# A change to a kernel

A Trainium2 kernel in raw Bass. Each change is traced through the code before it is run; then its result is given, and at the end why.

## The inputs

The reference program's inputs, by name, type and shape:

~~~text
x: float32 [8, 256, 512]
ctx_2048: float32 [8, 256, 512]
g_xattn: float32 [1]
g_ffn: float32 [1]
L0_xattn_time_decay: float32 [512]
L0_xattn_time_first: float32 [512]
L0_ffn_Wg: float32 [512, 4]
L0_ffn_bg: float32 [4]
L0_ffn_W1: float32 [4, 512, 2048]
L0_ffn_W2: float32 [4, 2048, 512]
~~~

## The kernel

This version passes the check below. Parts that the changes do not touch are left out, as marked.

~~~python
from contextlib import ExitStack
import math
import numpy as np
import concourse.bass as bass
from concourse import mybir
P = 128
BATCH, SEQ, D = 8, 256, 512
N = BATCH * SEQ
E, H, TOPK = 4, 2048, 2
CAP = N // E
TT = N // P
CT = D // P
HT = H // P
ST = CAP // P
SPT = SEQ // P
GROUPS = (1, 2, 2, 2, 1)
NG = len(GROUPS)
FIRST = tuple(SPT * sum(GROUPS[:g]) for g in range(NG + 1))
UNITS = NG * CT
UN = 2 * SEQ
RING = 8
SHIFT = 7.5
DIGIT = 3
LANES = 1 << DIGIT
ROUNDS = 10
Q = P // (E * LANES)
HB = 4
WARM = 12
FAR = 10000.0
EPS = 1e-5
START = 4
U_LEAST = -62.0
ALU = mybir.AluOpType
ACT = mybir.ActivationFunctionType
AX = mybir.AxisListType
# ... lines 36 to 40 left out
RMAX = bass.bass_isa.ReduceOp.max
C_ID, C_TRI, C_GRP, C_IOTA, C_TOK, C_TIE, C_RESET, C_ONE, C_LANE = 0, 128, 256, 384, 512, 528, 544, 672, 680
C_ALL = C_LANE + ROUNDS
def shift(r):
    return DIGIT * (ROUNDS - 1 - r)
def tiles_of(g):
    return range(FIRST[g], FIRST[g + 1])
def runs(a, b):
    cuts = [a] + [t for t in range(a + 1, b) if t % RING == 0] + [b]
    return list(zip(cuts[:-1], cuts[1:]))
def group_of(tile):
    return max(g for g in range(NG) if FIRST[g] <= tile)
def stats_in(step):
    if step < 0:
        return [t for g in range(2) for t in tiles_of(g)]
    found = []
    for g in range(2, NG):
        last = CT * (g - 1)
        for k, t in enumerate(tiles_of(g)):
            if last - len(tiles_of(g)) + 1 + k == step:
                found.append(t)
    return found
def moments_in(step):
    return [g for g in range(1, NG) if CT * (g - 1) == step]
def rows_in(step):
    if step < 0:
        return list(tiles_of(0))
    g = step // CT + 1
    if g >= NG:
        return []
    tiles = list(tiles_of(g))
    half = (len(tiles) + 1) // 2
    at = step % CT - (1 if g > 1 else 0)
    return tiles[half * at:half * (at + 1)] if 0 <= at < 2 else []
def rows_out(step):
    g = step // CT - 1
    if g < 0:
        return []
    k = step % CT
    tiles = tiles_of(g)
    return [tiles[k]] if k < len(tiles) else []
def constant_table():
# ... lines 83 to 86 left out
    t[:, C_ONE:C_ONE + LANES] = np.tile(np.eye(LANES), (P // LANES, 1))
# ... lines 88 to 94 left out
def program(nc, x, ctx_in, g_xattn, g_ffn, time_decay, time_first, wg, bg, w1, w2, consts, out):
    xn2_table = nc.dram_tensor("xn2_table", (N, D), F32, kind="Internal").ap()
# ... lines 97 to 104 left out
    with stack:
        def sb(name, shape, dt=F32):
            return stack.enter_context(nc.sbuf_tensor(name, shape, dt))
        def sem(name):
            return stack.enter_context(nc.semaphore(name))
# ... lines 110 to 119 left out
        wg_raw = sb("wg_raw", [P, CT, E])
        wg_mean = sb("wg_mean", [P, E])
        bg_b = sb("bg_b", [P, E])
        gates = sb("gates", [P, 2])
        tgate = sb("tgate", [P, 2])
        td = sb("td", [P, 2, CT])
        chan = sb("chan", [P, 7, CT])
        r2_all = sb("r2_all", [P, TT])
        def part(home, at, dims, dt=F32):
            cols = math.prod(dims)
            words = cols * (2 if dt in (F16, BF16) else 4) // 4
            v = home[:, at[0]:at[0] + words]
            at[0] += words
            v = v if dt == F32 else v.bitcast(dt)
            if len(dims) == 2:
                return v.rearrange("p (a b) -> p a b", a=dims[0])
            if len(dims) == 3:
                return v.rearrange("p (a b c) -> p a b c", a=dims[0], b=dims[1])
            return v
        x_sb = rows[:, :].rearrange("p (t d) -> p t d", t=TT)
        w2_raw = rows[:, :].rearrange("p (t d) -> p t d", t=HT)
        at = [0]
        c_sb = part(early, at, (RING, D))
        ek = part(early, at, (RING, D))
        assert at[0] <= 8 * 1024
        at = [0]
        w1_hi = part(early, at, (CT, H), F16)
        w1_lo = part(early, at, (CT, H), F16)
        assert at[0] <= 8 * 1024
        at = [0]
        mv = part(arena, at, (RING, D))
        decay = part(arena, at, (CT, 2 * UN))
        den = part(arena, at, (2, UN))
        num = part(arena, at, (2, UN))
        rden = part(arena, at, (2, UN))
        y_a = part(arena, at, (2, UN))
        x1t = part(arena, at, (2, CT, UN))
        xn2 = part(arena, at, (RING, D))
        state = part(arena, at, (2, 2 * UN + 8))
        assert at[0] <= 23 * 1024
        at = [0]
        prob_x = part(arena, at, (TT // Q, P))
        scratch = part(arena, at, (TT // Q * P,), BF16)
        beats = part(arena, at, (TT, E * E))
        ties = part(arena, at, (TT, E * E))
        tot = part(arena, at, (2 * E * TT,))
        inc = part(arena, at, (2 * E * TT,))
        pre = part(arena, at, (2 * E * TT,))
        at = [0]
        w2_hi = part(arena, at, (HT, D), F16)
        w2_lo = part(arena, at, (HT, D), F16)
        h_hi = part(arena, at, (HT, CAP), F16)
        h_lo = part(arena, at, (HT, CAP), F16)
        tok = part(arena, at, (ST, D))
        tok_hi = part(arena, at, (CT, CAP), F16)
        tok_lo = part(arena, at, (CT, CAP), F16)
        h_f = part(arena, at, (HB, CAP))
        y_c = part(arena, at, (2, D))
        assert at[0] <= 23 * 1024
        spent = h_f[:, :, :].rearrange("p a c -> p (a c)").bitcast(BF16).rearrange("p (a c) -> p a c", a=2)
        hot = part(arena, at, (TT, P), F16)
        assert at[0] <= 24 * 1024
        bn1 = sb("bn1", [P, TT, 6])
        mv1 = sb("mv1", [P, TT, 2])
        var1 = sb("var1", [P, TT])
        r1 = sb("r1", [P, TT])
        nb1 = sb("nb1", [P, TT])
        sum2 = sb("sum2", [P, TT])
        neg2 = sb("neg2", [P, TT])
        sq2 = sb("sq2", [P, TT])
        var2 = sb("var2", [P, TT])
        square = sb("square", [P, D], BF16)
        bn2 = sb("bn2", [P, SPT * GROUPS[-1], 6])
        mv2 = sb("mv2", [P, SPT * GROUPS[-1], 2])
        mhalf = sb("mhalf", [P, TT])
        lg = sb("lg", [P, TT, E])
        assigned = sb("assigned", [P, TT, E])
        lmax = sb("lmax", [P, TT])
        psum_r = sb("psum_r", [P, TT])
        prob = sb("prob", [P, TT, E])
        pex = sb("pex", [P, TT, E])
        cand = sb("cand", [P, 2], I32)
        base = sb("base", [P, 2], I32)
        nxt = sb("nxt", [P, 2], I32)
        digit = sb("digit", [P, 2], I32)
        cnt = sb("cnt", [P, 2])
        spot = sb("spot", [P, LANES], F16)
        reached = sb("reached", [P, LANES])
        steps_up = sb("steps_up", [P, 2])
        group16 = sb("group16", [P, P], F16)
        kept = sb("kept", [P, 2, ST])
        flags = sb("flags", [P, 2, E, TT], BF16)
        pos = sb("pos", [P, 2, E, TT])
        posi = sb("posi", [P, E, TT], I32)
        slot_a = sb("slot_a", [P, E, TT], I32)
        slot_b = sb("slot_b", [P, E, TT], I32)
        in_a = sb("in_a", [P, E, TT, ST], F16)
        put = sb("put", [P, E, TT, ST * 4], F16)
        vals = sb("vals", [P, E, TT, 4], F16)
        rest = sb("rest", [P, E, TT])
        idx = sb("idx", [P, E, ST], U32)
        plist = sb("plist", [P, E, ST])
        wmax = sb("wmax", [P, 2, 4])
        wtop = sb("wtop", [P, 2])
        wall = sb("wall", [P, 2])
        wpow = sb("wpow", [P, 2])
        down = sb("down", [P, 2])
        up = sb("up", [P, 2])
        yscale = sb("yscale", [P, ST])
        ps = stack.enter_context(nc.psum_tensor("ps", [P, 8, 512], F32))
        PX, PR, PL = 4, [5, 6], 7
        PC, PW, PF, PG, PI = 7, 4, 5, 6, 4
        PH, PY, PT, PT0 = [0, 1, 6, 7], [2, 3], [4, 5], [2, 3, 4, 5]
        s_cst = sem("constants_landed")
        s_td = sem("channel_scalars_landed")
        s_wg = sem("router_landed")
        s_x = [sem(f"x_landed_{k}") for k in range(SPT + NG - 1)]
        s_c = [sem(f"ctx_landed_{k}") for k in range(NG + 1)]
        s_x1st = [sem(f"x1_stored_{g}") for g in range(NG)]
        s_xn2st = [sem(f"xn2_stored_{g}") for g in range(NG)]
        s_w1 = sem("w1_landed")
        s_w2 = sem("w2_landed")
        setup_d = sem("setup_dve")
        setup_a = sem("setup_act")
        setup_p = sem("setup_pe")
        s_decay = sem("decay_ready")
        s_mhalf = sem("mhalf_ready")
        s_bn1 = sem("bn1_done")
        s_mv1 = sem("moments1_ready")
        s_var1 = sem("var1_done")
        s_r1 = sem("r1_ready")
        s_nb = sem("shift1_ready")
        s_ek = sem("ek_rows_ready")
        s_m = sem("m_rows_ready")
        s_kv = sem("m_and_ek_transposed")
        s_xt = sem("x_transposed")
        s_scan = sem("state_scanned")
        s_fix = sem("state_starts_set")
        s_den = sem("den_ready")
        s_num = sem("num_ready")
        s_ln = sem("ln_done")
        s_r = sem("rden_ready")
        s_y = sem("y_ready")
        s_x1t = sem("x1t_ready")
        s_row = sem("x1_rows_in_psum")
        s_lgt = sem("logits_in_psum")
        s_x1 = sem("x1_rows_ready")
        s_neg2 = sem("neg2_done")
        s_sq2 = sem("squares_summed")
        s_bn2 = sem("bn2_done")
        s_mv2 = sem("moments2_ready")
        s_var2 = sem("var2_done")
        s_r2 = sem("r2_ready")
        s_xn2 = sem("xn2_ready")
        b_dve = sem("stage_b_dve")
        b_exp = sem("exp_done")
        b_shift = sem("shifted_ready")
        b_rsum = sem("softmax_sum_ready")
        b_wide = sem("wide_probs_ready")
        b_lanes = sem("lanes_filled")
        b_cand = sem("cand_ready")
        b_cnt = sem("count_ready")
        b_spot = sem("counts_placed")
        b_reached = sem("lanes_reached")
        b_lane_n = sem("lanes_counted")
        b_digit = sem("digit_ready")
        b_base = sem("base_ready")
        b_next = sem("next_base_ready")
        b_thr = sem("threshold_ready")
        b_thrall = sem("threshold_everywhere")
        b_p = sem("list_weights_steps")
        b_flags = sem("flags_ready")
        b_prefix = sem("prefix_ready")
        b_hot = sem("hot_ready")
        b_hotused = sem("hot_used")
        b_taken = sem("list_taken")
        c_tok = [sem(f"tokens_landed_{k}") for k in range(ST)]
        c_tokt = sem("tokens_transposed")
        c_tokhi = sem("token_hi_ready")
        c_toklo = sem("token_lo_ready")
        c_wtop = sem("weight_top_ready")
        c_wmaxed = sem("weight_chunks_reduced")
        c_wall = sem("weight_top_shared")
        c_topt = sem("weight_top_transposed")
        c_w2sum = sem("w2_magnitudes_summed")
        c_wpow = sem("weight_power_ready")
        c_wpow2 = sem("weight_power_bounded")
        c_wpow3 = sem("weight_power_inverted")
        c_down = sem("weight_scale_ready")
        c_w1hi = sem("w1_hi_ready")
        c_w1lo = sem("w1_lo_ready")
        c_w2hi = sem("w2_hi_ready")
        c_w2lo = sem("w2_lo_ready")
        c_h = sem("h_in_psum")
        c_gelu = sem("gelu_ready")
        c_hhi = sem("h_hi_ready")
        c_hlo = sem("h_lo_ready")
        c_y = sem("y_in_psum")
        c_yscs = sem("yscale_steps")
        c_yout = sem("y_rows_ready")
        c_add = [sem("rows_added_0"), sem("rows_added_1")]
        def start(eng, *sems):
            for x in sems:
                eng.sem_inc(x, START)
        passed = {name: sem(f"passed_{name}") for name in ("pe", "act", "pool", "dve")}
        def hold(eng, name):
            eng.sem_inc(passed[name], 1)
        def pair(u, first, last):
            both = ps[:, 2 * (u % 2):2 * (u % 2) + 2, :].rearrange("p b s -> p (b s)")
            return both[:, first:last]
        def length(u):
            return GROUPS[u // CT] * SEQ
        def starts(ap, u):
            return ap.rearrange("p (b s) -> p b s", s=SEQ)[:, :, 0:1]
        block = stack.enter_context(nc.Block())
        @block.sync
        def _(sp):
            def rows_of(v, first, last):
                return v[:, first:last, :]
            for t in range(SPT):
                sp.dma_start(x_sb[:, t:t + 1, :], rows_of(x_v, t, t + 1)).then_inc(s_x[t], 16)
            sp.dma_start(cst[:, :], consts).then_inc(s_cst, 16)
            sp.dma_start(c_sb[:, 0:SPT, :], rows_of(c_v, 0, SPT)).then_inc(s_c[0], 16)
            for g in range(1, NG):
                a, b = FIRST[g], FIRST[g + 1]
                sp.dma_start(x_sb[:, a:b, :], rows_of(x_v, a, b)).then_inc(s_x[SPT + g - 1], 16)
                if g == 1:
                    sp.dma_start(c_sb[:, a:b, :], rows_of(c_v, a, b)).then_inc(s_c[1], 16)
                    sp.dma_start(wg_raw[:, :, :], wg.rearrange("(k p) e -> p k e", p=P)).then_inc(s_wg, 16)
                    sp.dma_start(bg_b[:, :], bg.partition_broadcast(P)).then_inc(s_wg, 16)
                if g == 2:
                    sp.dma_start(c_sb[:, a:RING, :], rows_of(c_v, a, RING)).then_inc(s_c[2], 16)
            start(sp, s_w1, s_w2)
            sp.wait_ge(s_m, FIRST[3] - RING)
            sp.dma_start(c_sb[:, 0:FIRST[3] - RING, :], rows_of(c_v, RING, FIRST[3])).then_inc(s_c[3], 16)
            sp.wait_ge(s_m, FIRST[4] - RING)
            sp.dma_start(c_sb[:, FIRST[3] - RING:FIRST[4] - RING, :], rows_of(c_v, FIRST[3], FIRST[4])).then_inc(s_c[4], 16)
            sp.wait_ge(s_m, FIRST[5] - RING)
            sp.dma_start(c_sb[:, FIRST[4] - RING:FIRST[5] - RING, :], rows_of(c_v, FIRST[4], FIRST[5])).then_inc(s_c[5], 16)
            sp.dma_start(w1_raw[:, :, :], w1_v[:, 0]).then_inc(s_w1, 16)
            for g in range(NG):
                a, b = FIRST[g], FIRST[g + 1]
                sp.wait_ge(s_x1, b)
                sp.dma_start(out_v[:, a:b, :], x_sb[:, a:b, :]).then_inc(s_x1st[g], 16)
                sp.wait_ge(s_xn2, b)
                for i, j in runs(a, b):
                    sp.dma_start(xn2_v[:, i:j, :], xn2[:, i % RING:i % RING + j - i, :]).then_inc(s_xn2st[g], 16)
            for g in range(NG):
                sp.wait_ge(s_x1st[g], 16)
            sp.dma_start(w2_raw[:, :, :], w2_v[:, 0]).then_inc(s_w2, 16)
            with sp.Fori(1, E) as e:
                sp.wait_ge(c_w1hi, START + e * CT)
                sp.wait_ge(c_w1lo, START + e * CT)
                sp.dma_start(w1_raw[:, :, :], w1_v[:, bass.ds(e, 1)].rearrange("p a k h -> p (a k) h")).then_inc(s_w1, 16)
                sp.wait_ge(c_w2hi, START + e * HT)
                sp.wait_ge(c_w2lo, START + e * HT)
                sp.dma_start(w2_raw[:, :, :], w2_v[:, bass.ds(e, 1)].rearrange("p a t d -> p (a t) d")).then_inc(s_w2, 16)
        @block.tensor
        def _(pe):
            start(pe, b_prefix, c_tokt, c_h, c_y)
            def kv(u):
                g, ct = u // CT, u % CT
                if u >= 2:
                    pe.wait_ge(s_den if GROUPS[g] > 1 else s_num, u - 1)
                for i, t in enumerate(tiles_of(g)):
                    if ct == 0:
                        pe.wait_ge(s_ek, t + 1)
                    nc.tensor.transpose(pair(u, length(u) + i * P, length(u) + (i + 1) * P), ek[:, t % RING, ct * P:(ct + 1) * P], ident)
                if u >= 2:
                    pe.wait_ge(s_num, u - 1)
                for i, t in enumerate(tiles_of(g)):
                    if ct == 0:
                        pe.wait_ge(s_m, t + 1)
                    last = nc.tensor.transpose(pair(u, i * P, (i + 1) * P), mv[:, t % RING, ct * P:(ct + 1) * P], ident)
                last.then_inc(s_kv, 1)
            def xt(u):
                g, ct = u // CT, u % CT
                if u >= 1:
                    pe.wait_ge(s_x1t, u)
                for i, t in enumerate(tiles_of(g)):
                    last = nc.tensor.transpose(ps[:, PX, i * P:(i + 1) * P], x_sb[:, t, ct * P:(ct + 1) * P], ident)
                last.then_inc(s_xt, 1)
            def residual_rows(t):
                g = group_of(t)
                part_t = slice((t - FIRST[g]) * P, (t - FIRST[g] + 1) * P)
                pe.wait_ge(s_x1t, CT * (g + 1))
                if t >= 2:
                    pe.wait_ge(s_x1, t - 1)
                for k in range(CT):
                    last = nc.tensor.transpose(ps[:, PR[t % 2], k * P:(k + 1) * P], x1t[:, g % 2, k, part_t], ident)
# ... lines 410 to 433 left out
            def top_everywhere(count, m, bank):
                pe.wait_ge(c_wtop, START + count)
                nc.tensor.transpose(ps[:, bank, 0:P], wtop[:, m:m + 1].to_broadcast([P, P]), ident).then_inc(c_topt, 1)
            top_everywhere(1, 0, PW)
            pe.wait_ge(b_wide, 1)
# ... lines 439 to 455 left out
            def next_list(e):
                for t in range(TT):
                    if t % (TT // 2) == 0:
                        pe.wait_ge(b_hot, e * 2 + t // (TT // 2) + 3)
                    last = nc.tensor.matmul(ps[:, PI, 0:ST * 4], hot[:, t, :],
                                            put[:, bass.ds(e + 1, 1), t, :].rearrange("p a c -> p (a c)"),
                                            start=t == 0, stop=t == TT - 1)
                last.then_inc(b_hotused, 1)
            def tokens(done, blocks):
                for s in range(ST):
                    pe.wait_ge(c_tok[s], (done + 1) * 16)
                pe.wait_ge(b_taken, done * 2 + 2)
                for k in blocks:
                    if k >= 2:
                        pe.wait_ge(c_tokhi, START + done * CT + k - 1)
                        pe.wait_ge(c_toklo, START + done * CT + k - 1)
                    for s in range(ST):
                        last = nc.tensor.transpose(ps[:, PT[k % 2], s * P:(s + 1) * P], tok[:, s, k * P:(k + 1) * P], ident)
                    last.then_inc(c_tokt, 1)
            def keep_warm(count):
                for k in range(count):
                    nc.tensor.matmul(ps[:, PH[0], :], w1_hi[:, 0, 0:P], w1_hi[:, 0, 0:CAP], start=True, stop=True)
            def first_tokens():
                pe.wait_ge(c_w1hi, START + CT)
                keep_warm(WARM)
                pe.wait_ge(b_taken, 2)
                for s in range(ST):
                    if s > 0:
                        keep_warm(3)
                    pe.wait_ge(c_tok[s], 16)
                    for k in range(CT):
                        last = nc.tensor.transpose(ps[:, PT0[k], s * P:(s + 1) * P], tok[:, s, k * P:(k + 1) * P], ident)
                        if s == ST - 1:
                            last.then_inc(c_tokt, 1)
# ... lines 490 to 507 left out
            def down_block(e, s):
                pe.wait_ge(c_yout, START + e * ST + max(s - 1, 0))
                for t in range(HT):
                    if s == 0:
                        pe.wait_ge(c_hhi, START + e * HT + t + 1)
                        pe.wait_ge(c_hlo, START + e * HT + t + 1)
                        pe.wait_ge(c_w2hi, START + e * HT + t + 1)
                        pe.wait_ge(c_w2lo, START + e * HT + t + 1)
                    for n, (h, w) in enumerate(((h_hi, w2_hi), (h_hi, w2_lo), (h_lo, w2_hi))):
                        last = nc.tensor.matmul(ps[:, PY[s % 2], :], h[:, t, s * P:(s + 1) * P], w[:, t, :],
                                                start=t == 0 and n == 0, stop=t == HT - 1 and n == 2)
                last.then_inc(c_y, 1)
# ... lines 520 to 534 left out
        def _(act):
# ... lines 536 to 551 left out
            def set_decay(k):
                v = decay[:, k, :].rearrange("p (b s) -> p b s", s=SEQ)[:, :, 1:SEQ]
                nc.scalar.activation(v, v, ACT.Identity, bias=chan[:, 1, k:k + 1]).then_inc(s_decay, 1)
            def exp_rows(t):
                act.wait_ge(s_nb, 2 * (group_of(t) + 1))
                if t >= RING:
                    act.wait_ge(s_kv, CT * (group_of(t - RING) + 1))
                nc.scalar.activation(ek[:, t % RING, :], x_sb[:, t, :], ACT.Exp,
                                     bias=nb1[:, t:t + 1], scale=r1[:, t:t + 1]).then_inc(s_ek, 1)
            def take_rows(t):
                act.wait_ge(s_row, t + 1)
                nc.scalar.activation(x_sb[:, t, :], ps[:, PR[t % 2], :], ACT.Copy, accum_out=sum2[:, t:t + 1]).then_inc(s_x1, 1)
            def sum_squares(t):
                act.wait_ge(s_x1, t + 1)
                nc.scalar.activation(neg2[:, t:t + 1], sum2[:, t:t + 1], ACT.Copy, scale=-1.0 / D).then_inc(s_neg2, 1)
                act.wait_ge(s_neg2, t + 1)
                nc.scalar.activation(square[:, :], x_sb[:, t, :], ACT.Square, bias=neg2[:, t:t + 1],
                                     accum_out=sq2[:, t:t + 1]).then_inc(s_sq2, 1)
            def one_over_den(u):
                cols = slice(0, length(u))
                act.wait_ge(s_den, u + 1)
                if u >= 2:
                    act.wait_ge(s_y, u - 1)
                nc.scalar.activation(rden[:, u % 2, cols], den[:, u % 2, cols], ACT.Ln,
                                     scale=chan[:, 5, u % CT:u % CT + 1]).then_inc(s_ln, 1)
                act.wait_ge(s_ln, u + 1)
                nc.scalar.activation(rden[:, u % 2, cols], rden[:, u % 2, cols], ACT.Exp, scale=-1.0).then_inc(s_r, 1)
# ... lines 579 to 598 left out
            def w1_high(e):
                act.wait_ge(c_down, START + 2 * e + 1)
                for k in range(CT):
                    nc.scalar.activation(w1_hi[:, k, :], w1_raw[:, k, :], ACT.Copy, scale=down[:, 0:1]).then_inc(c_w1hi, 1)
            def w2_magnitudes(e):
                act.wait_ge(s_w2, START + (e + 1) * 16)
                act.wait_ge(c_hlo, START + e * HT)
                for k in range(CT):
                    some = w2_raw[:, k * HT // CT:(k + 1) * HT // CT, :].rearrange("p a b -> p (a b)")
                    act.wait_ge(c_w2sum, START + e * CT + max(k - 1, 0))
                    nc.scalar.activation(spent[:, k % 2, :], some, ACT.Abs, scale=1.0 / (HT * D // CT),
                                         accum_out=wmax[:, 1, k:k + 1]).then_inc(c_w2sum, 1)
            def token_high(done, blocks, bank=PT * 2):
                for k in blocks:
                    act.wait_ge(c_tokt, START + done * CT + k + 1)
                    nc.scalar.copy(tok_hi[:, k, :], ps[:, bank[k], :]).then_inc(c_tokhi, 1)
# ... lines 615 to 638 left out
                token_high(e + 1, (0, 1))
                w2_magnitudes(e + 1)
                token_high(e + 1, (2, 3))
            gelu_and_w2(E - 1)
        @block.gpsimd
        def _(pool):
            start(pool, c_wall)
            nc.gpsimd.memset(mhalf[:, :], -0.5).then_inc(s_mhalf, 1)
            pool.wait_ge(s_mhalf, 1)
            def scales1(g):
                some = slice(FIRST[g], FIRST[g + 1])
                pool.wait_ge(s_mv1, FIRST[g + 1])
                hold(pool, "pool")
                nc.gpsimd.tensor_scalar(var1[:, some], mv1[:, some, 1], EPS, None, ALU.add).then_inc(s_var1, 1)
                pool.wait_ge(s_var1, g + 1)
                nc.gpsimd.tensor_tensor(r1[:, some], var1[:, some], mhalf[:, some], ALU.pow).then_inc(s_r1, 1)
            def m_rows(t):
                if t < SPT:
                    pool.wait_ge(s_c[0], 16)
                elif t < FIRST[2]:
                    pool.wait_ge(s_c[1], 16)
                elif t < RING:
                    pool.wait_ge(s_c[2], 16)
                else:
                    pool.wait_ge(s_c[group_of(t) + 1 if t >= FIRST[3] else 3], 16)
                pool.wait_ge(s_ek, t + 1)
                hold(pool, "pool")
                nc.gpsimd.tensor_tensor(mv[:, t % RING, :], ek[:, t % RING, :], c_sb[:, t % RING, :], ALU.mult).then_inc(s_m, 1)
            def quotient(u):
                cols = slice(0, length(u))
                pool.wait_ge(s_r, u + 1)
                pool.wait_ge(s_num, u + 1)
                if u >= 2:
                    pool.wait_ge(s_x1t, u - 1)
                nc.gpsimd.tensor_tensor(y_a[:, u % 2, cols], num[:, u % 2, cols], rden[:, u % 2, cols], ALU.mult).then_inc(s_y, 1)
            def scales2(g):
                some = slice(FIRST[g], FIRST[g + 1])
                if g < NG - 1:
                    pool.wait_ge(s_sq2, FIRST[g + 1])
                    hold(pool, "pool")
                    nc.gpsimd.tensor_scalar(var2[:, some], sq2[:, some], 1.0 / D, EPS, ALU.mult, ALU.add).then_inc(s_var2, 1)
                else:
                    pool.wait_ge(s_mv2, FIRST[g + 1] - FIRST[g])
                    hold(pool, "pool")
                    nc.gpsimd.tensor_scalar(neg2[:, some], mv2[:, :, 0], -1.0, None, ALU.mult).then_inc(s_neg2, 1)
                    nc.gpsimd.tensor_scalar(var2[:, some], mv2[:, :, 1], EPS, None, ALU.add).then_inc(s_var2, 1)
                pool.wait_ge(s_var2, g + 1)
                nc.gpsimd.tensor_tensor(r2_all[:, some], var2[:, some], mhalf[:, some], ALU.pow).then_inc(s_r2, 1)
            def norm2(t):
                pool.wait_ge(s_r2, group_of(t) + 1)
                if t >= FIRST[NG - 1]:
                    pool.wait_ge(s_neg2, FIRST[NG - 1] + 1)
                if t >= RING:
                    g = group_of(t - RING)
                    pool.wait_ge(s_xn2st[g], 16 * len(runs(FIRST[g], FIRST[g + 1])))
                hold(pool, "pool")
                nc.gpsimd.tensor_scalar(xn2[:, t % RING, :], x_sb[:, t, :], neg2[:, t:t + 1], r2_all[:, t:t + 1],
                                        ALU.add, ALU.mult).then_inc(s_xn2, 1)
            scales1(0)
            for t in rows_in(-1):
                m_rows(t)
            scales1(1)
            for u in range(UNITS):
                for t in rows_in(u):
                    m_rows(t)
                before = u // CT - 2
                if before >= 0:
                    if u % CT == 0:
                        scales2(before)
                    for t in tiles_of(before)[u % CT:u % CT + 1]:
                        norm2(t)
                for g in moments_in(u):
                    if g > 1:
                        scales1(g)
                quotient(u)
            scales2(NG - 2)
            scales2(NG - 1)
            def share_top(count, m):
                pool.wait_ge(c_wtop, START + count)
                pool.wait_ge(c_wpow, START + count - 1)
                hold(pool, "pool")
                nc.gpsimd.partition_all_reduce(wall[:, m:m + 1], wtop[:, m:m + 1], P, RMAX).then_inc(c_wall, 1)
            def gather(e):
                pool.wait_ge(b_taken, 2 * e + 1)
                hold(pool, "pool")
                for s in range(ST):
                    nc.gpsimd.indirect_dma_start(tok[:, s, :], None, xn2_table,
                                                 bass.IndirectOffsetOnAxis(ap=idx[:, e, s:s + 1], axis=0),
                                                 bounds_check=N - 1, compute_op=ALU.bypass).then_inc(c_tok[s], 16)
            def scatter(e, tiles):
                for s in tiles:
                    pool.wait_ge(c_yout, START + e * ST + s + 1)
                    hold(pool, "pool")
                    nc.gpsimd.indirect_dma_start(out_rows, bass.IndirectOffsetOnAxis(ap=idx[:, e, s:s + 1], axis=0),
                                                 y_c[:, s % 2, :], None,
                                                 bounds_check=N - 1, compute_op=ALU.add).then_inc(c_add[s % 2], 16)
            def added(e):
                for n in range(2):
                    pool.wait_ge(c_add[n], (e + 1) * 16 * ST // 2)
            for t in range(FIRST[NG - 2], TT):
                norm2(t)
            for g in range(NG):
                pool.wait_ge(s_xn2st[g], 16 * len(runs(FIRST[g], FIRST[g + 1])))
                pool.wait_ge(s_x1st[g], 16)
            gather(0)
            for e in range(E - 1):
                pool.wait_ge(c_tokt, START + (e + 1) * CT)
                gather(e + 1)
                share_top(2 * e + 3, 0)
                scatter(e, [0, 1, 2])
                share_top(2 * e + 4, 1)
                scatter(e, [3])
                added(e)
            scatter(E - 1, range(ST))
            added(E - 1)
        @block.vector
        def _(dve):
            start(dve, b_flags, c_toklo, c_wtop, c_wpow, c_wpow2, c_down, c_w1lo, c_w2lo, c_hhi, c_hlo, c_yscs, c_yout)
            nc.vector.memset(ones32[:, :], 1.0 / D).then_inc(setup_d, 1)
            nc.vector.memset(decay[:, :, :].rearrange("p a b -> p (a b)"), 0.0).then_inc(setup_d, 1)
            dve.wait_ge(s_td, 16 * 4)
            nc.vector.tensor_scalar(chan[:, 2, :], td[:, 1, :], U_LEAST, None, ALU.max).then_inc(setup_d, 1)
            dve.wait_ge(setup_d, 3)
            nc.vector.tensor_scalar(chan[:, 4, :], chan[:, 2, :], 0.0, SHIFT, ALU.min, ALU.add).then_inc(setup_d, 1)
            def moments(t):
                dve.wait_ge(s_x[t if t < SPT else SPT + group_of(t) - 1], 16)
                nc.vector.bn_stats(bn1[:, t, :], x_sb[:, t, :]).then_inc(s_bn1, 1)
            def gather_moments(t):
                dve.wait_ge(s_bn1, t + 1)
                nc.vector.bn_aggr(mv1[:, t, :], bn1[:, t, :]).then_inc(s_mv1, 1)
            def shifts1(g):
                some = slice(FIRST[g], FIRST[g + 1])
                dve.wait_ge(s_r1, g + 1)
                nc.vector.tensor_tensor(nb1[:, some], mv1[:, some, 0], r1[:, some], ALU.mult).then_inc(s_nb, 1)
                dve.wait_ge(s_nb, 2 * g + 1)
                nc.vector.tensor_scalar(nb1[:, some], nb1[:, some], -1.0, -SHIFT, ALU.mult, ALU.add).then_inc(s_nb, 1)
            def scan(u):
                size = 2 * length(u)
                dve.wait_ge(s_kv, u + 1)
                if u < CT:
                    dve.wait_ge(s_decay, u + 1)
                if u >= 2:
                    dve.wait_ge(s_num, u - 1)
                nc.vector.tensor_tensor_scan(state[:, u % 2, 1:size + 1], decay[:, u % CT, 0:size], pair(u, 0, size),
                                             0.0, ALU.mult, ALU.add).then_inc(s_scan, 1)
            def set_starts(u):
                size = 2 * length(u)
                dve.wait_ge(s_scan, u + 1)
                nc.vector.tensor_copy(starts(state[:, u % 2, 0:size], u), starts(pair(u, 0, size), u)).then_inc(s_fix, 1)
            def sums(u):
                n, size, c = u % 2, length(u), chan[:, 3, u % CT:u % CT + 1]
                dve.wait_ge(s_fix, u + 1)
                if u >= 2:
                    dve.wait_ge(s_ln, u - 1)
                nc.vector.scalar_tensor_tensor(den[:, n, 0:size], state[:, n, size:2 * size], c, pair(u, size, 2 * size),
                                               ALU.mult, ALU.add).then_inc(s_den, 1)
                if u >= 2:
                    dve.wait_ge(s_y, u - 1)
                nc.vector.scalar_tensor_tensor(num[:, n, 0:size], state[:, n, 0:size], c, pair(u, 0, size),
                                               ALU.mult, ALU.add).then_inc(s_num, 1)
            def residual(u):
                g, ct, size = u // CT, u % CT, length(u)
                dve.wait_ge(s_y, u + 1)
                dve.wait_ge(s_xt, u + 1)
                if g >= 2:
                    dve.wait_ge(s_lgt, FIRST[g - 1])
                nc.vector.scalar_tensor_tensor(x1t[:, g % 2, ct, 0:size], y_a[:, u % 2, 0:size], chan[:, 6, ct:ct + 1],
                                               ps[:, PX, 0:size], ALU.mult, ALU.add).then_inc(s_x1t, 1)
            def top_chunk(k):
                dve.wait_ge(s_w1, START + 16)
                nc.vector.tensor_reduce(wmax[:, 0, k:k + 1], w1_raw[:, k, :], AX.X, ALU.max,
                                        apply_absolute_value=True).then_inc(c_wmaxed, 1)
            for g in range(2):
                for t in tiles_of(g):
                    moments(t)
                for t in tiles_of(g):
                    gather_moments(t)
                if g == 0:
                    shifts1(0)
            dve.wait_ge(setup_a, 5)
            nc.vector.tensor_scalar(chan[:, 6, :], chan[:, 5, :], tgate[:, 0:1], None, ALU.mult).then_inc(setup_d, 1)
            for u in range(UNITS):
                scan(u)
                if u == 0:
                    shifts1(1)
                for t in stats_in(u):
                    moments(t)
                set_starts(u)
                for t in stats_in(u):
                    gather_moments(t)
                if u > 0:
                    residual(u - 1)
                if u == 2:
                    dve.wait_ge(setup_p, 1)
                    nc.vector.tensor_copy(wg_mean[:, :], ps[:, PL, 0:E]).then_inc(setup_p, 1)
                    dve.wait_ge(setup_p, 2)
                    nc.vector.tensor_tensor(wg_c[:, :, :], wg_raw[:, :, :], wg_mean[:, :].unsqueeze(1).to_broadcast([P, CT, E]),
                                            ALU.subtract).then_inc(setup_d, 1)
                sums(u)
                for g in moments_in(u):
                    if g > 1:
                        shifts1(g)
            top_chunk(0)
            residual(UNITS - 1)
            nc.vector.memset(ones16[:, :], 1.0).then_inc(setup_d, 1)
            dve.wait_ge(s_cst, 16)
            nc.vector.tensor_copy(tri16[:, :], cst[:, C_TRI:C_TRI + P]).then_inc(setup_d, 1)
            nc.vector.tensor_copy(group16[:, :], cst[:, C_GRP:C_GRP + P]).then_inc(setup_d, 1)
            top_chunk(1)
            for i, t in enumerate(tiles_of(NG - 1)):
                dve.wait_ge(s_x1, t + 1)
# ... lines 850 to 855 left out
            dve.wait_ge(c_wmaxed, CT)
            nc.vector.tensor_reduce(wtop[:, 0:1], wmax[:, 0, :], AX.X, ALU.max).then_inc(c_wtop, 1)
            steps = [0]
            def step(ins, of=1):
                steps[0] += of
                ins.then_inc(b_dve, 1)
                dve.wait_ge(b_dve, steps[0])
            def over_experts(ap):
                return ap.unsqueeze(2).to_broadcast([P, TT, E])
            dve.wait_ge(s_r2, NG)
            dve.wait_ge(s_lgt, TT)
            step(nc.vector.tensor_tensor(lg[:, :, :], ps[:, PL, 0:TT * E].rearrange("p (t e) -> p t e", e=E),
                                         over_experts(r2_all[:, :]), ALU.mult))
            step(nc.vector.tensor_tensor(lg[:, :, :], lg[:, :, :], bg_b[:, :].unsqueeze(1).to_broadcast([P, TT, E]), ALU.add))
            mine = lg[:, :, :].unsqueeze(3).to_broadcast([P, TT, E, E])
# ... lines 871 to 892 left out
            def widest(count, m, bank):
                dve.wait_ge(c_topt, count)
                nc.vector.tensor_reduce(wall[:, m:m + 1], ps[:, bank, 0:P], AX.X, ALU.max).then_inc(c_wall, 1)
            def power_of(count, m):
                dve.wait_ge(c_wall, START + count)
                nc.vector.tensor_scalar(wpow[:, m:m + 1].bitcast(I32), wall[:, m:m + 1].bitcast(I32), 0x7F800000, None,
                                        ALU.bitwise_and).then_inc(c_wpow, 1)
            def bounded_power(count, m):
                dve.wait_ge(c_wpow, START + count)
                nc.vector.tensor_scalar(wpow[:, m:m + 1], wpow[:, m:m + 1], 2.0 ** -100, 0.125, ALU.max, ALU.mult).then_inc(c_wpow2, 1)
            def scales_of(count, m):
                dve.wait_ge(c_wpow2, START + count)
                nc.vector.tensor_copy(up[:, m:m + 1], wpow[:, m:m + 1]).then_inc(c_wpow3, 1)
                nc.vector.reciprocal(down[:, m:m + 1], wpow[:, m:m + 1]).then_inc(c_down, 1)
            def power_scale(count, m):
                power_of(count, m)
                bounded_power(count, m)
                scales_of(count, m)
                dve.wait_ge(c_down, START + count)
# ... lines 912 to 933 left out
            def lane(r):
                return cst[:, C_LANE + r:C_LANE + r + 1].bitcast(I32)
# ... lines 936 to 954 left out
                dve.wait_ge(b_lane_n, r + 1)
                nc.vector.tensor_scalar(reached[:, :], ps[:, PC, 0:LANES], float(CAP), None, ALU.is_ge, ALU.add,
                                        accum_out=steps_up[:, 0:1]).then_inc(b_reached, 1)
                dve.wait_ge(b_reached, r + 1)
                nc.vector.tensor_scalar(digit[:, 0:1], steps_up[:, 0:1], -1.0, float(1 << shift(r)), ALU.add, ALU.mult).then_inc(b_digit, 1)
                dve.wait_ge(b_digit, r + 1)
                if r == 0:
                    nc.vector.tensor_tensor(cand[:, 0:1], digit[:, 0:1], lane(1), ALU.bitwise_or).then_inc(b_cand, 1)
                elif r < ROUNDS - 1:
                    dve.wait_ge(b_next, r)
                    nc.vector.tensor_tensor(cand[:, 0:1], digit[:, 0:1], nxt[:, 0:1], ALU.bitwise_or).then_inc(b_cand, 1)
            dve.wait_ge(b_base, ROUNDS - 1)
            nc.vector.tensor_tensor(base[:, 0:1], base[:, 0:1], digit[:, 0:1], ALU.bitwise_or).then_inc(b_thr, 1)
            step(nc.vector.tensor_scalar(vals[:, :, :, 3], rest[:, :, :], 2048.0, None, ALU.mult))
            dve.wait_ge(b_thrall, 1)
            thr_b = ps[:, PW, 0:E * LANES].rearrange("p (e l) -> p e l", e=E)[:, :, 0:1].to_broadcast([P, E, TT])
            nc.vector.tensor_tensor(flags[:, 0], prob_e, thr_b, ALU.is_gt).then_inc(b_flags, 1)
            nc.vector.tensor_tensor(flags[:, 1], prob_e, thr_b, ALU.is_equal).then_inc(b_flags, 1)
            dve.wait_ge(b_prefix, START + 2)
            step(nc.vector.tensor_copy(tot[:, :], ps[:, PG, 0:2 * E * TT]))
            step(nc.vector.tensor_tensor_scan(inc[:, :], cst[:, C_RESET:C_RESET + 2 * E * TT], tot[:, :], 0.0, ALU.mult, ALU.add))
            step(nc.vector.tensor_tensor(pre[:, :], inc[:, :], tot[:, :], ALU.subtract))
            step(nc.vector.tensor_tensor(pre[:, :], pre[:, :], ps[:, PF, 0:2 * E * TT], ALU.add))
            pre4 = pre[:, :].rearrange("p (a e t) -> p a e t", a=2, e=E)
            above = inc[:, :].rearrange("p (a e t) -> p a e t", a=2, e=E)[:, 0, :, TT - 1:TT].to_broadcast([P, E, TT])
            step(nc.vector.tensor_tensor(pre4[:, 1], pre4[:, 1], above, ALU.add))
            step(nc.vector.scalar_tensor_tensor(pos[:, :, :, :].rearrange("p a e t -> p (a e t)"), pre[:, :], -FAR,
                                                flags[:, :, :, :].rearrange("p a e t -> p (a e t)"), ALU.add, ALU.mult))
            step(nc.vector.scalar_tensor_tensor(posi[:, :, :], pos[:, 0], FAR, pos[:, 1], ALU.add, ALU.add))
            nc.vector.tensor_scalar(slot_b[:, :, :], posi[:, :, :], P - 1, None, ALU.bitwise_and).then_inc(b_dve, 1)
            step(nc.vector.tensor_scalar(slot_a[:, :, :], posi[:, :, :], 7, None, ALU.logical_shift_right), 2)
            step(nc.vector.tensor_tensor(in_a[:, :, :, :], slot_a[:, :, :].unsqueeze(3).to_broadcast([P, E, TT, ST]),
                                         cst[:, C_IOTA:C_IOTA + ST].unsqueeze(1).unsqueeze(1).to_broadcast([P, E, TT, ST]),
                                         ALU.is_equal))
            def slots(e):
                nc.vector.tensor_tensor(put[:, e, :, :].rearrange("p t (a c) -> p t a c", a=ST),
                                        in_a[:, e].unsqueeze(3).to_broadcast([P, TT, ST, 4]),
                                        vals[:, e].unsqueeze(2).to_broadcast([P, TT, ST, 4]), ALU.mult)
                if e >= 1:
                    dve.wait_ge(b_hotused, e)
                for n in range(2):
                    half = slice(n * TT // 2, (n + 1) * TT // 2)
                    nc.vector.tensor_tensor(hot[:, half, :],
                                            cst[:, C_IOTA:C_IOTA + P].unsqueeze(1).to_broadcast([P, TT // 2, P]),
                                            slot_b[:, e, half].unsqueeze(2).to_broadcast([P, TT // 2, P]),
                                            ALU.is_equal).then_inc(b_hot, 1)
            def take_list(e):
                dve.wait_ge(b_hotused, e + 1)
                lists = ps[:, PI, 0:ST * 4].rearrange("p (a c) -> p a c", a=ST)
                nc.vector.tensor_copy(idx[:, e, :], lists[:, :, 0]).then_inc(b_taken, 1)
                nc.vector.tensor_copy(kept[:, 0, :], lists[:, :, 3]).then_inc(b_p, 1)
                dve.wait_ge(b_p, e * 2 + 1)
                nc.vector.scalar_tensor_tensor(kept[:, 1, :], kept[:, 0, :], 1.0 / 2048, lists[:, :, 2], ALU.mult, ALU.add).then_inc(b_p, 1)
                dve.wait_ge(b_p, e * 2 + 2)
                nc.vector.scalar_tensor_tensor(plist[:, e, :], kept[:, 1, :], 1.0 / 2048, lists[:, :, 1], ALU.mult, ALU.add).then_inc(b_taken, 1)
            def weight_scale(count, m, raw):
                flat = raw.rearrange("p a b -> p (a b)")
                nc.vector.tensor_reduce(wtop[:, m:m + 1], flat, AX.X, ALU.max, apply_absolute_value=True).then_inc(c_wtop, 1)
                power_scale(count, m)
            def w2_top(e):
                dve.wait_ge(c_w2sum, START + (e + 1) * CT)
                nc.vector.tensor_reduce(wtop[:, 1:2], wmax[:, 1, :], AX.X, ALU.max).then_inc(c_wtop, 1)
            def w1_low(e, parts):
                dve.wait_ge(c_w1hi, START + (e + 1) * CT)
                for q in parts:
                    some = slice(q * CAP, (q + 1) * CAP)
                    nc.vector.scalar_tensor_tensor(w1_lo[:, :, some], w1_raw[:, :, some], down[:, 0:1], w1_hi[:, :, some],
                                                   ALU.mult, ALU.subtract).then_inc(c_w1lo, 1)
            def token_low(done, blocks, bank=PT * 2):
                for k in blocks:
                    dve.wait_ge(c_tokhi, START + done * CT + k + 1)
                    nc.vector.tensor_tensor(tok_lo[:, k, :], ps[:, bank[k], :], tok_hi[:, k, :], ALU.subtract).then_inc(c_toklo, 1)
            def halves_of_h_and_w2(e, first, last):
                hold(dve, "dve")
                with dve.Fori(first, last) as g:
                    for q in range(HB):
                        at = g * HB + q
                        one = bass.ds(at, 1)
                        def row(ap):
                            return ap[:, one, :].rearrange("p a d -> p (a d)")
                        dve.wait_ge(c_w2hi, START + e * HT + at + 1)
                        nc.vector.scalar_tensor_tensor(row(w2_lo), row(w2_raw), down[:, 1:2], row(w2_hi),
                                                       ALU.mult, ALU.subtract).then_inc(c_w2lo, 1)
                        dve.wait_ge(c_gelu, START + e * HT + at + 1)
                        nc.vector.tensor_scalar(row(h_hi), h_f[:, q, :], down[:, 0:1], None, ALU.mult).then_inc(c_hhi, 1)
                        dve.wait_ge(c_hhi, START + e * HT + at + 1)
                        nc.vector.scalar_tensor_tensor(row(h_lo), h_f[:, q, :], down[:, 0:1], row(h_hi),
                                                       ALU.mult, ALU.subtract).then_inc(c_hlo, 1)
            def row_scale(e):
                nc.vector.tensor_scalar(yscale[:, :], plist[:, e, :], tgate[:, 1:2], up[:, 0:1],
                                        ALU.mult, ALU.mult).then_inc(c_yscs, 1)
                dve.wait_ge(c_yscs, START + 2 * e + 1)
                nc.vector.tensor_scalar(yscale[:, :], yscale[:, :], up[:, 1:2], None, ALU.mult).then_inc(c_yscs, 1)
                dve.wait_ge(c_yscs, START + 2 * e + 2)
            def take_y(e, s):
                dve.wait_ge(c_y, START + e * ST + s + 1)
                if e > 0 or s >= 2:
                    dve.wait_ge(c_add[s % 2], 16 * (e * (ST // 2) + s // 2))
                nc.vector.tensor_scalar(y_c[:, s % 2, :], ps[:, PY[s % 2], :], yscale[:, s:s + 1], None, ALU.mult).then_inc(c_yout, 1)
            slots(0)
            take_list(0)
            w2_top(0)
            widest(2, 1, PC)
            power_scale(2, 1)
            dve.wait_ge(c_tok[1], 16)
            w1_low(0, (0, 1))
            token_low(0, range(CT), PT0)
            w1_low(0, (2, 3))
            for e in range(E - 1):
                dve.wait_ge(c_y, START + e * ST)
                halves_of_h_and_w2(e, 0, 2)
                slots(e + 1)
                halves_of_h_and_w2(e, 2, HT // HB)
                take_list(e + 1)
                row_scale(e)
                dve.wait_ge(s_w1, START + (e + 2) * 16)
                weight_scale(e * 2 + 3, 0, w1_raw)
                take_y(e, 0)
                w1_low(e + 1, range(CT))
                take_y(e, 1)
                token_low(e + 1, (0, 1))
                take_y(e, 2)
                token_low(e + 1, (2, 3))
                w2_top(e + 1)
                power_scale(e * 2 + 4, 1)
                take_y(e, 3)
            dve.wait_ge(c_y, START + (E - 1) * ST)
            halves_of_h_and_w2(E - 1, 0, HT // HB)
            row_scale(E - 1)
            for s in range(ST):
                take_y(E - 1, s)
_INS = ["x", "ctx_2048", "g_xattn", "g_ffn", "L0_xattn_time_decay", "L0_xattn_time_first",
        "L0_ffn_Wg", "L0_ffn_bg", "L0_ffn_W1", "L0_ffn_W2"]
def kernel(**inputs):
    import concourse.bacc as bacc
    from concourse.bass_utils import run_bass_kernel_spmd
    nc = bacc.Bacc("TRN2", target_bir_lowering=False, num_devices=1)
    arrays, args = {}, []
    for name in _INS:
        a = np.ascontiguousarray(inputs[name])
        arrays[f"in_{name}"] = a
        args.append(nc.dram_tensor(f"in_{name}", a.shape, mybir.dt.from_np(a.dtype), kind="ExternalInput").ap())
    arrays["in_constants"] = constant_table()
    args.append(nc.dram_tensor("in_constants", (P, C_ALL), F32, kind="ExternalInput").ap())
    args.append(nc.dram_tensor("result", (BATCH, SEQ, D), F32, kind="ExternalOutput").ap())
    program(nc, *args)
    r = run_bass_kernel_spmd(nc, [arrays], core_ids=[0])
    return r.results[0]["result"]
~~~

## The check

Each version is built for the chip and then run in the instruction-level simulator with its race detector on. The run must end, and the outputs must be finite and agree with the reference within bounds. A version can fail by a data race, a semaphore race, a deadlock, NaN or inf, wrong values, a read of memory that it has not written, or a refusal by the build. The simulator fills memory that was never written with NaN and refuses most reads of bytes that still belong to an earlier tile. The race detector takes semaphore waits and drains, with what follows from them, as order. Queue order serves between TensorE's matmuls and transposes, except in the row-tile case below; on another engine it does not order a compute instruction's write after an earlier compute instruction's read, whatever the distance. It also counts as data races, when nothing orders them, two engines on one PSUM bank and 32-partition quadrant, reads included; two matmuls from different row tiles of one tiling mode into one bank and quadrant; and two Pool instructions in which different Q7 cores both read or both write the same 16 partitions, the cores being counted from each operand's start partition. A wait on an engine's compute instruction covers its earlier compute instructions. Most reads of SBUF or PSUM bytes last written under another tensor's name are refused, padding included.

## Change 1, to the kernel above

~~~diff
--- before.py
+++ after.py
@@ -222,6 +222,7 @@
         wmax = sb("wmax", [P, 2, 4])
         wtop = sb("wtop", [P, 2])
         wall = sb("wall", [P, 2])
+        wfirst = sb("wfirst", [P, 2])
         wpow = sb("wpow", [P, 2])
         down = sb("down", [P, 2])
         up = sb("up", [P, 2])
@@ -301,6 +302,7 @@
         c_wmaxed = sem("weight_chunks_reduced")
         c_wall = sem("weight_top_shared")
         c_topt = sem("weight_top_transposed")
+        c_first = sem("all_reduce_loaded")
         c_w2sum = sem("w2_magnitudes_summed")
         c_wpow = sem("weight_power_ready")
         c_wpow2 = sem("weight_power_bounded")
@@ -741,6 +743,9 @@
                 pool.wait_ge(s_xn2st[g], 16 * len(runs(FIRST[g], FIRST[g + 1])))
                 pool.wait_ge(s_x1st[g], 16)
             gather(0)
+            pool.wait_ge(c_wtop, START + 2)
+            nc.gpsimd.partition_all_reduce(wfirst[:, :], wtop[:, :], P, RMAX).then_inc(c_first, 1)
+            pool.wait_ge(c_first, 1)
             for e in range(E - 1):
                 pool.wait_ge(c_tokt, START + (e + 1) * CT)
                 gather(e + 1)
@@ -1057,9 +1062,9 @@
             widest(2, 1, PC)
             power_scale(2, 1)
             dve.wait_ge(c_tok[1], 16)
-            w1_low(0, (0, 1))
+            w1_low(0, (0,))
             token_low(0, range(CT), PT0)
-            w1_low(0, (2, 3))
+            w1_low(0, (1, 2, 3))
             for e in range(E - 1):
                 dve.wait_ge(c_y, START + e * ST)
                 halves_of_h_and_w2(e, 0, 2)
@@ -1070,9 +1075,10 @@
                 dve.wait_ge(s_w1, START + (e + 2) * 16)
                 weight_scale(e * 2 + 3, 0, w1_raw)
                 take_y(e, 0)
-                w1_low(e + 1, range(CT))
+                w1_low(e + 1, (0, 1))
                 take_y(e, 1)
                 token_low(e + 1, (0, 1))
+                w1_low(e + 1, (2, 3))
                 take_y(e, 2)
                 token_low(e + 1, (2, 3))
                 w2_top(e + 1)
~~~

### Trace

1. The diff, hunk by hunk.
 - SBUF: `wfirst` `[P, 2]` F32, 8 bytes per partition.
 - Semaphore: `c_first`.
 - Pool: after `gather(0)`, a wait for `c_wtop` at `START + 2`, an all-reduce reading `wtop[:, :]` into `wfirst[:, :]`, and Pool's own wait for `c_first`.
 - Vector, prologue: `w1_low(0, ...)` split (0) and (1, 2, 3) around `token_low`.
 - Vector, loop: `w1_low(e + 1, ...)` split (0, 1) and (2, 3), the second part after `token_low(e + 1, (0, 1))`.

2. Is the added read of `wtop` initialised? Column 0 is written by the `wtop[:, 0:1]` reduce over `wmax[:, 0, :]`, raising `c_wtop` from 4 to 5. Column 1 is written by `w2_top(0)`, raising it to 6. Pool waits for 6, so both columns have landed. The operands are SBUF F32, `[128, 2]` in and out, the form `share_top` uses one column wide. `wfirst` has one writer and no reader, so its bytes raise no question.

3. Can Pool's added wait stall the kernel? `w2_top(0)` needs `take_list(0)` and `c_w2sum` at START + 4, neither of which needs anything Pool does after `gather(0)`. The indirect DMAs of `gather(0)` are issued beforehand, so `c_tok` can reach 16. No cycle shows in the printed lines.

4. Who next writes `wtop`, and does anything hold that write behind Pool's read? At e = 0 the vector queue reaches `weight_scale(3, 0, w1_raw)`, which writes `wtop[:, 0:1]` and takes `c_wtop` to 7. The waits printed between `w2_top(0)` and that write are:
 - `c_topt` 2, from TensorE; `c_wall` 6, raised by the vector engine's own `widest`; `c_wpow`, `c_wpow2`, `c_down`, its own.
 - `c_tok[1]` 16, from `gather(0)`, issued before the all-reduce.
 - `c_w1hi`, `c_tokhi`, `c_w2hi`, `c_gelu`, from ScalarE.
 - `b_hotused` 1 in `slots(1)` and 2 in `take_list(1)`, from TensorE.
 - `s_w1` at START + 32, from the sync queue, which waits for `c_w1hi` and `c_w1lo` at START + 4.
 None is an increment made by Pool after the all-reduce.

5. Could an indirect path through left-out lines carry the order? The Pool increments after the all-reduce are `c_first`, awaited only by Pool, and then those of `gather(1)`. That gather waits `b_taken` at 3, and its `hold` comes after this wait. `b_taken` 3 is raised inside `take_list(1)`. From there to the `wtop` write the vector engine waits only on its own `b_p` and `c_yscs`, and on `s_w1` 36. The w1 transfer behind `s_w1` was released by `c_w1hi` 8 and `c_w1lo` 8; the latter is raised in the prologue, and the sync loop has no wait on Pool. So `c_tok` at 32, `c_add` and later `c_wall` values cannot be in the chain, whatever TensorE and ScalarE do in `up_product` and `gelu_and_w2`.

6. Does the passing pattern protect the old reads? `share_top(3, 0)` reads column 0 and raises `c_wall` to 7, awaited by `power_of(3, 0)` before any later vector write. The new all-reduce has no such consumer: `power_scale(2, 1)` uses `widest` instead. Column 1 is different: `w2_top(1)` follows `token_low(1, ...)`, whose data needs `gather(1)`, issued after Pool's `c_first` wait. Only column 0 is exposed.

7. Do the moved `w1_low` parts lose a count? The prologue raises `c_w1lo` 1 + 3 = 4 times, the loop 2 + 2 = 4. `down[:, 0:1]` keeps its value until the next `weight_scale`, and `power_scale(e * 2 + 4, 1)` writes column 1. The sync queue still refills `w1_raw` only after all four parts. At e = 0 the late pair waits for nothing beyond `token_low`, whose `c_tokhi` 10 needs `gather(1)`, released by `b_taken` 3 already raised. The TensorE order is partly left out, but `token_low(1, (2, 3))` stood ahead of later work before too.

8. Is `c_wtop` itself a semaphore fault? Only the vector engine raises it, monotonically, so value 6 always means its second reduce.

9. Forecast: the first expected fault is a write-after-read on `wtop[:, 0]`, Pool's all-reduce against the vector reduce in `weight_scale(3, 0, w1_raw)`. A long time gap makes values likely right, yet no semaphore orders the pair, and the detector goes by order. The `w1_low` moves appear sound. A data race is forecast.

Verdict before the run: it fails with a data race (chance of passing: 6 in 100).

### Result

The version failed with a data race.

~~~text
RaceCondition: Single-core race (core 0)
WRITE(wtop) without proper synchronization with prior op READ(wtop) which is Pool instruction #85, but this WRITE is only synchronized with Pool instructions through #79.
Prior Instruction I-2803 :  PL PartitionAllReduce wait:S[weight_top_ready]>=6 out=[dt.float32@wfirst_set:[[2, 128], [1, 2]]] in=[dt.float32@wtop_set:[[2, 128], [1, 2]]] isa_opcode=240 verify=True op_name=PartitionAllReduce _channels=128 _reduce_op=ReduceOp.max  update:S[all_reduce_loaded]++1
Current Instruction I-3948 : DVE TensorReduce wait:S[w1_landed]>=36 out=[dt.float32@wtop_set:[[2, 128], [1, 1]]] in=[dt.float32@w1_raw_set:[[8192, 128], [1, 8192]]] op=AluOpType.max axis=AxisListType.X apply_absolute_value=True  update:S[weight_top_ready]++1
~~~

## Trying a fix

Steps 4 and 9 found this: the WRITE is `weight_scale(3, 0, w1_raw)`, held only by `s_w1` 36 and covered through Pool #79, while the READ is all-reduce #85. One repair is a vector wait for `c_first` 1 before that write.

~~~diff
--- before.py
+++ after.py
@@ -1074,4 +1074,5 @@
                 row_scale(e)
                 dve.wait_ge(s_w1, START + (e + 2) * 16)
+                dve.wait_ge(c_first, 1)
                 weight_scale(e * 2 + 3, 0, w1_raw)
                 take_y(e, 0)
~~~

The wait puts the all-reduce's completion before the next write of either `wtop` column. It cannot close a cycle: Pool raises `c_first` after `gather(0)` and `c_wtop` 6, both released earlier in the vector queue. `c_first` has one increment, so later passes through the loop meet it already satisfied. The remaining risk is an order in the left-out lines that the moved `w1_low` parts disturb. That risk looks small, since all counts and refill waits still match. Chance of passing: 91 in 100.

The patched version passed the check.

The run confirms the cure under the check, though the patched version was not run on a chip. The tries' "held only by `s_w1` 36" is too narrow: that wait stands on the write itself, and the waits of step 4 precede it in the vector queue. By the printed waits, a wait for `c_first` just after `w2_top(0)` would also serve; that was not run. No run tested the `w1_low` moves alone.

## Why change 1 failed

The deciding rule is the check's: a write after another engine's read needs semaphore order. Before the change no Pool instruction read `wtop` this early, since `widest` took the first maxima through TensorE and `c_topt`.

The Trainium skill's overview states that engines run in parallel and that unsynced access to the same memory is a hazard, so the pair is unordered on a chip too. The code shows the outputs would not suffer: `wfirst` has no reader. That chip behaviour was not run.

The trace in hindsight. The forecast was right, by the real cause. Step 4 found the pair, and step 5 closed every indirect path by the `b_taken` 3 argument.

Step 4 is false in "The waits printed between `w2_top(0)` and that write are:". The list omits `c_y` at 4, met by TensorE's `start`, and the vector engine's own `c_hhi`, `b_p` and `c_yscs`. Step 5 supplies the last two, and none is raised by Pool, so the finding stands.

Step 9's "values likely right" is a guess, not run; the firmer fact is that `wfirst` has no reader.

The patched version keeps the `w1_low` splits of step 7, which settles that doubt for the check. Steps 3 and 7 leaned partly on left-out TensorE and ScalarE order.

To carry over. When an added instruction reads a buffer that another engine rewrites, find the next write and check that it waits, directly or through other engines, on something that follows the read. A completion semaphore awaited only by the reading engine gives that write no order by itself; the writer can wait on that semaphore too, as in the patch, or on something that comes after that wait, as the write of column 1 does in step 6.
